# A change to a kernel

A Trainium2 kernel in raw Bass. Each change is traced through the code before it is run; then its result is given, and at the end why.

## The inputs

From the reference program:

~~~python
kernel_name = 'mk_decoder_preln_d1_seqx_r8_ec0aa5'
~~~

The reference program's inputs, by name, type and shape:

~~~text
x: float32 [2, 256, 256]
ctx_2048: float32 [2, 512, 256]
mask_BxS2_bk0: bool [2, 512]
L0_attn_Wq: float32 [256, 256]
L0_attn_bq: float32 [256]
L0_attn_Wk: float32 [256, 256]
L0_attn_bk: float32 [256]
L0_attn_Wv: float32 [256, 256]
L0_attn_bv: float32 [256]
L0_attn_Wo: float32 [256, 256]
L0_attn_bo: float32 [256]
L0_ffn_router_weight: float32 [16, 256]
L0_ffn_router_bias: float32 [16]
L0_ffn_gate_up_proj: float32 [16, 256, 512]
L0_ffn_gate_up_proj_bias: float32 [16, 512]
L0_ffn_down_proj: float32 [16, 256, 256]
L0_ffn_down_proj_bias: float32 [16, 256]
~~~

## The kernel

This version passes the check below. Parts that the changes do not touch are left out, as marked.

~~~python
import math
from contextlib import ExitStack
import concourse.bass as bass
from concourse import mybir
F32 = mybir.dt.float32
F32R = mybir.dt.float32r
BF16 = mybir.dt.bfloat16
U8 = mybir.dt.uint8
ALU = mybir.AluOpType
ACT = mybir.ActivationFunctionType
AX = mybir.AxisListType
P = 128
B, S, D = 2, 256, 256
M = 512
H, DH = 16, 16
E, F = 16, 256
TOP_K = 4
T = B * S
NC = T // P
QC = S // P
KD = D // P
KM = M // P
HG = 4
NG = H // HG
G8 = P // DH
BLK = 3
HP = 32
EPS = 1e-5
ALPHA, LIMIT = 1.702, 7.0
GLU_MAX = LIMIT / (1.0 + math.exp(-ALPHA * LIMIT))
NEG = -1e30
HUGE = 3e38
GU = 2 * F * KD
DW = D * KD
def decoder_layer(nc, x_d, ctx_d, ctxT_d, wqkv_d, wo_d, params_d, rows_d, mask_d, dbias_d, we_d, out_d):
    ctx = ExitStack()
    with ctx:
        def sb(name, shape, dt=F32):
            return ctx.enter_context(nc.sbuf_tensor(name, shape, dt))
        def sem(name):
            return ctx.enter_context(nc.semaphore(name))
        PS = ctx.enter_context(nc.psum_tensor("PS", [P, 8, 512], F32))
        first_use = ExitStack()
        x = first_use.enter_context(nc.sbuf_tensor("x", [P, NC, D], F32))
        ctxT = first_use.enter_context(nc.sbuf_tensor("ctxT", [P, B * KD, M], F32))
        wqkv = first_use.enter_context(nc.sbuf_tensor("wqkv", [P, 3, KD, D], F32))
        first_use.close()
        keys_high0 = sb("keys_high0", [P, KD, M], F32R)
        keys_low = sb("keys_low", [P, B * KD, M], F32R)
        keys_high1 = sb("keys_high1", [P, KD, M], F32R)
        rest_of_wqkv = sb("rest_of_wqkv", [P, KD, D])
        ctx_sb = sb("ctx_sb", [P, B * KM, D])
        wo = sb("wo", [P, KD, D])
        params = sb("params", [P, 4 + 4 * E + KD * E])
        rows = sb("rows", [P, 2 * D + E])
        mask8 = sb("mask8", [P, B * M], U8)
        dbias = sb("dbias", [E, D])
        raw_g = [sb(f"raw_g{i}", [P, GU]) for i in range(2)]
        raw_w = [sb(f"raw_w{i}", [P, DW]) for i in range(2)]
        bq, bk = params[:, 0:2], params[:, 2:4]
        gub = params[:, 4:4 + 4 * E].rearrange("p (e g m) -> p e g m", e=E, g=2)
        routerT = params[:, 4 + 4 * E:].rearrange("p (k e) -> p k e", k=KD)
        bv_b, bo_b, rb_b = rows[:, 0:D], rows[:, D:2 * D], rows[:, 2 * D:]
        ident = sb("ident", [P, P])
        causal = sb("causal", [P, BLK * P])
        headmask = sb("headmask", [P, G8])
        parity = sb("parity", [P, 2])
        warm = sb("warm", [P, 512], BF16)
        half = sb("half", [P, NC])
# ... lines 70 to 75 left out
        kT = sb("kT", [P, KD, T])
        qpar = sb("qpar", [P, KD, 2, T])
        vp = sb("vp", [P, NC, H, HP])
        pr = sb("pr", [P, 2, 2, BLK * P])
        pt = sb("pt", [P, 2, HG, BLK, P])
# ... lines 81 to 118 left out
        score = sb("score", [P, NC, E])
        scoreT = sb("scoreT", [E, T])
        XH = sb("XH", [P, KD, T], F32R)
        XL = sb("XL", [P, KD, T], F32R)
        WHg = [sb(f"WHg{i}", [P, KD, 2, F], F32R) for i in range(2)]
        WLg = [sb(f"WLg{i}", [P, KD, 2, F], F32R) for i in range(2)]
        WHd = [sb(f"WHd{i}", [P, KD, D], F32R) for i in range(2)]
        WLd = [sb(f"WLd{i}", [P, KD, D], F32R) for i in range(2)]
        HH = [sb(f"HH{i}", [P, KD, T], F32R) for i in range(2)]
        HL = [sb(f"HL{i}", [P, KD, T], F32R) for i in range(2)]
        bup1 = sb("bup1", [P, E, 2])
        kh, kl = ([X[0][:, m, :] for m in range(KD)] for X in (HH, HL))
        qh, ql = ([X[1][:, m, :].rearrange("p (r b q) -> p r b q", r=2, b=B) for m in range(KD)] for X in (HH, HL))
        q2 = [qpar[:, m, :, :].rearrange("p r (b c q) -> p r b c q", b=B, c=QC)[:, :, :, QC - 1, :] for m in range(KD)]
        keys_flat = qpar[:, :, :, :].rearrange("p k r t -> p (k r t)")
        pt_flat = pt[:, :, :, :, :].rearrange("p s h c q -> p (s h c q)")
        xp = [keys_flat[:, i * M:(i + 1) * M] for i in range(2)]
        xpt = [keys_flat[:, (2 + i) * M:(3 + i) * M].rearrange("p (c q) -> p c q", q=P) for i in range(2)]
        cth, ctl = [keys_high0[:, :, :], keys_high1[:, :, :]], [keys_low[:, b * KD:(b + 1) * KD, :] for b in range(B)]
        glu, upc, hid = (pt_flat[:, i * KD * T:(i + 1) * KD * T].rearrange("p (m t) -> p m t", m=KD) for i in range(3))
        acc = x3
        qkv_in = [sem(f"w{n}_in") for n in "qkv"]
        x_in = [sem(f"x_in{c}") for c in range(NC)]
        param_in, row_in, ctx_in, ctxT_in, wo_in, mask_in, dbias_in = (
            sem(n) for n in ("param_in", "row_in", "ctx_in", "ctxT_in", "wo_in", "mask_in", "dbias_in"))
        raw_g_in = [sem(f"raw_g_in{i}") for i in range(2)]
# ... lines 145 to 153 left out
        q_done, k_done, v_done = sem("q_done"), sem("k_done"), sem("v_done")
        parity_done, mask_done, causal_done = sem("parity_done"), sem("mask_done"), sem("causal_done")
        sc_done, max_done, exp_done, pT_done = sem("sc_done"), sem("max_done"), sem("exp_done"), sem("pT_done")
        pt_done = [sem(f"pt_done{j}") for j in range(2)]
        av_done, o_done = sem("av_done"), sem("o_done")
# ... lines 159 to 162 left out
        yh_done, yl_done = sem("yh_done"), sem("yl_done")
        xs_done, xbias_done, xexp_done, xpT_done = sem("xs_done"), sem("xbias_done"), sem("xexp_done"), sem("xpT_done")
        xpt_done, xav_done, x3_done = sem("xpt_done"), sem("xav_done"), sem("x3_done")
        xh_done, xl_done = sem("xh_done"), sem("xl_done")
        kh_done, kl_done, qh_done, ql_done = (sem(n) for n in ("kh_done", "kl_done", "qh_done", "ql_done"))
        logit_ps, dlog_done, elog_done, score_done = sem("logit_ps"), sem("dlog_done"), sem("elog_done"), sem("score_done")
        scoreT_ps, scoreT_done, dbias_ps = sem("scoreT_ps"), sem("scoreT_done"), sem("dbias_ps")
        whg_done, wlg_done, whd_done, wld_done = sem("whg_done"), sem("wlg_done"), sem("whd_done"), sem("wld_done")
        gu_done, glu_done, up_done, upc_done = (sem(n) for n in ("gu_done", "glu_done", "up_done", "upc_done"))
        hid_done, hh_done, hl_done, y_done, acc_done = (
            sem(n) for n in ("hid_done", "hh_done", "hl_done", "y_done", "acc_done"))
        out_done = sem("out_done")
        XS_BANK, XT_BANK, XV_BANK = (7, 2, 4, 5), (3, 4, 6, 3), (1, 2, 4, 5)
        NV = 2 * B * NG
        Q_BANK = (2, 7)
        TAIL = 2 * NG + 3
        block = ctx.enter_context(nc.Block())
        def wait(eng, s, value):
            if not isinstance(value, int) or value > 0:
                eng.wait_ge(s, value)
        LAST = E - 1
        LAST_BANK = (6, 6, 7, 0)
        PARTS = [(b, m) for b in range(B) for m in range(KD)]
        def all_experts(eng, body, last):
            for e in (0, 1):
                body(e, e, 0)
            with eng.Fori(1, E // 2 - 1) as pair:
                for slot in (0, 1):
                    body(pair * 2 + slot, slot, pair)
            body(LAST - 1, 0, LAST // 2)
            last()
# ... lines 194 to 196 left out
        def _(sp):
            for c in (0, 2):
                sp.dma_start(x[:, c, :], xv[:, c, :]).then_inc(x_in[c], 16)
            for j in (1, 0, 2):
                sp.dma_start(wqkv[:, j], wqkv_d[:, j]).then_inc(qkv_in[j], 16)
            sp.dma_start(rows[:, :], rows_d.rearrange("(a n) -> a n", a=1).to_broadcast([P, 2 * D + E])).then_inc(row_in, 16)
            for e in range(2):
                sp.dma_start(raw_g[e][:, :], we_d[e, :, 0:GU]).then_inc(raw_g_in[e], 16)
                sp.dma_start(raw_w[e][:, :], we_d[e, :, GU:]).then_inc(raw_w_in[e], 16)
            sp.dma_start(wo[:, :, :], wo_d).then_inc(wo_in, 16)
            sp.dma_start(mask8[:, :], mask_d.rearrange("(a n) -> a n", a=1).to_broadcast([P, B * M])).then_inc(mask_in, 16)
            sp.dma_start(ctxT[:, :, :], ctxT_d).then_inc(ctxT_in, 16)
            sp.dma_start(ctx_sb[:, :, :], ctx_d.rearrange("b (c p) d -> p (b c) d", p=P)).then_inc(ctx_in, 16)
            sp.dma_start(dbias[:, :], dbias_d).then_inc(dbias_in, 16)
            with sp.Fori(1, E // 2) as pair:
                for slot in (0, 1):
                    sp.wait_ge(wlg_done, pair * 2 + slot - 1)
                    expert = we_d[bass.ts(pair * 2 + slot, 1)].rearrange("e p n -> p (e n)")
                    sp.dma_start(raw_g[slot][:, :], expert[:, 0:GU]).then_inc(raw_g_in[slot], 16)
                    sp.wait_ge(wld_done, pair * 2 + slot - 1)
                    sp.dma_start(raw_w[slot][:, :], expert[:, GU:]).then_inc(raw_w_in[slot], 16)
            for c in range(NC):
                sp.wait_ge(acc_done, NC * E + c + 1)
                sp.dma_start(ov[:, c, :], acc[:, c, :]).then_inc(out_done, 16)
            sp.wait_ge(out_done, 16 * NC)
        @block.gpsimd
        def _(pool):
            step = [0]
            def link(ins):
                step[0] += 1
                ins.then_inc(const_step, 1)
                pool.wait_ge(const_step, step[0])
            g = nc.gpsimd
            g.memset(warm[:, :], 0.0).then_inc(warm_done, 1)
# ... lines 231 to 233 left out
            g.affine_select(out=ident[:, :], in_=ident[:, :], compare_op=ALU.not_equal, fill=1.0, base=0,
                            pattern=[[-1, P]], channel_multiplier=1).then_inc(ident_done, 1)
            link(g.memset(headmask[:, :], -DH ** -0.25))
            link(g.affine_select(out=headmask[:, :], in_=headmask[:, :], compare_op=ALU.is_ge, fill=0.0, base=0,
                                 pattern=[[-DH, G8]], channel_multiplier=1))
            g.affine_select(out=headmask[:, :], in_=headmask[:, :], compare_op=ALU.is_ge, fill=0.0, base=DH - 1,
                            pattern=[[DH, G8]], channel_multiplier=-1).then_inc(mask_done, 1)
            link(g.memset(causal[:, :], 0.0))
            for cols in (slice(0, P), slice(2 * P, BLK * P)):
                g.affine_select(out=causal[:, cols], in_=causal[:, cols], compare_op=ALU.is_ge, fill=-NEG, base=0,
                                pattern=[[-1, P]], channel_multiplier=1).then_inc(causal_done, 1)
            g.memset(ones_f[:, :], 1.0)
            g.memset(vp[:, :, :, DH:HP], 1.0)
            def rstds(n):
                chunks = slice((n - 1) % B * QC, (n - 1) % B * QC + QC)
                pool.wait_ge(stat_done, n + 1)
                g.tensor_tensor(rstd[:, chunks], ve[:, chunks], half[:, chunks], ALU.pow).then_inc(rstd_done, 1)
            pool.wait_ge(row_in, 16)
            for c in range(NC):
                pool.wait_ge(x_in[c], 16)
                i = g.tensor_tensor(xb[:, c, :], x[:, c, :], bo_b, ALU.add)
            i.then_inc(xb_done, 1)
            def low_gate_up(e, slot):
                wait(pool, whg_done, e + 1)
                wait(pool, gu_done, (e - 1) * 4)
                g.tensor_tensor(WLg[slot][:, :, :, :].rearrange("p k g f -> p (k g f)"), raw_g[slot][:, :],
                                WHg[slot][:, :, :, :].rearrange("p k g f -> p (k g f)").bitcast(F32), ALU.subtract
                                ).then_inc(wlg_done, 1)
            def low_down(e, slot):
                wait(pool, whd_done, e + 1)
                wait(pool, y_done, (e - 1) * 2)
                g.tensor_tensor(WLd[slot][:, :, :].rearrange("p k d -> p (k d)"), raw_w[slot][:, :],
                                WHd[slot][:, :, :].rearrange("p k d -> p (k d)").bitcast(F32), ALU.subtract
                                ).then_inc(wld_done, 1)
            def low_keys(m):
                pool.wait_ge(kh_done, m + 1)
                g.tensor_tensor(kl[m], kT[:, m, :], kh[m].bitcast(F32), ALU.subtract).then_inc(kl_done, 1)
            def masks():
                def linked(ins):
                    step[0] += 1
                    ins.then_inc(const_step, 1)
                    pool.wait_ge(const_step, step[0])
                pool.wait_ge(mask_in, 16)
                linked(g.tensor_copy(pen[:, :], mask8[:, :]))
                pool.wait_ge(valid_done, B)
                for b in range(B):
                    g.tensor_scalar(pen[:, b * M:(b + 1) * M], pen[:, b * M:(b + 1) * M], valid[:, b:b + 1], -NEG,
                                    ALU.subtract, ALU.mult).then_inc(pen_done, 1)
            def split_router():
                pool.wait_ge(param_in, 16)
                g.tensor_copy(rth, routerT).then_inc(router_high, 1)
                pool.wait_ge(router_high, 1)
                g.tensor_tensor(rtl, routerT, rth.bitcast(F32), ALU.subtract).then_inc(router_low, 1)
            def split_keys(b):
                pool.wait_ge(ctxT_in, 16)
                if b == 1:
                    pool.wait_ge(v_ps, NC)
                raw = ctxT[:, b * KD:(b + 1) * KD, :]
                g.tensor_copy(cth[b], raw).then_inc(cth_done, 1)
                pool.wait_ge(cth_done, b + 1)
                g.tensor_tensor(ctl[b], raw, cth[b].bitcast(F32), ALU.subtract).then_inc(ctl_done, 1)
            def high_gate_up(e):
                pool.wait_ge(raw_g_in[e], 16)
                g.tensor_copy(WHg[e][:, :, :, :].rearrange("p k g f -> p (k g f)"), raw_g[e][:, :]).then_inc(whg_done, 1)
            def high_down(e):
                pool.wait_ge(raw_w_in[e], 16)
                g.tensor_copy(WHd[e][:, :, :].rearrange("p k d -> p (k d)"), raw_w[e][:, :]).then_inc(whd_done, 1)
            low_keys(0)
            low_keys(1)
            high_gate_up(0)
            low_gate_up(0, 0)
            high_down(0)
            low_down(0, 0)
            high_gate_up(1)
            low_gate_up(1, 1)
            split_router()
            split_keys(0)
            masks()
            split_keys(1)
            for n in range(1, 5):
                rstds(n)
            def expert(e, slot, pair):
                if not isinstance(e, int) or e + 2 < E:
                    low_gate_up(e + 2, slot)
                if not isinstance(e, int) or e + 1 < LAST:
                    low_down(e + 1, 1 - slot)
            def last():
                pass
            all_experts(pool, expert, last)
        @block.scalar
        def _(act):
# ... lines 325 to 334 left out
            act.wait_ge(lnT_done, 1)
            a.activation(xT[:, :, 0:S], PS[:, 0, :].rearrange("p (k n) -> p k n", k=KD), ACT.Copy).then_inc(xT_done[0], 1)
            def high_gate_up(e, slot, pair):
                act.wait_ge(raw_g_in[slot], pair * 16 + 16)
                wait(act, gu_done, (e - 1) * 4)
                a.activation(WHg[slot][:, :, :, :].rearrange("p k g f -> p (k g f)"), raw_g[slot][:, :], ACT.Copy
                             ).then_inc(whg_done, 1)
            def high_down(e, slot, pair):
                act.wait_ge(raw_w_in[slot], pair * 16 + 16)
                wait(act, y_done, (e - 1) * 2)
                a.activation(WHd[slot][:, :, :].rearrange("p k d -> p (k d)"), raw_w[slot][:, :], ACT.Copy
                             ).then_inc(whd_done, 1)
            def high_keys(m):
                act.wait_ge(k_done, m + 1)
                a.activation(kh[m], kT[:, m, :], ACT.Copy).then_inc(kh_done, 1)
            def high_queries(m):
                act.wait_ge(q_done, m + 1)
                for r in range(2):
                    i = a.activation(qh[m][:, r], q2[m][:, r], ACT.Copy)
                i.then_inc(qh_done, 1)
            high_keys(0)
            high_queries(0)
            high_keys(1)
            def exps(v):
                for j in range(2):
                    act.wait_ge(max_done, 2 * v + j + 1)
                    if v >= 2:
                        act.wait_ge(pT_done, 2 * v + j - 3)
                    for qc, cols in ((0, slice(0, P)), (1, slice(P, BLK * P))):
                        i = a.activation(pr[:, v % 2, j, cols], masked[:, v % 2, j, cols], ACT.Exp,
                                         bias=nmax[:, v % 2, j, qc:qc + 1], scale=-1.0)
                    i.then_inc(exp_done, 1)
            def context_exp(c):
                act.wait_ge(xbias_done, c + 1)
                a.activation(xp[c % 2], xp[c % 2], ACT.Exp, bias=xbias[:, c:c + 1], scale=xscale[:, c:c + 1],
                             accum_out=xsum[:, c:c + 1]).then_inc(xexp_done, 1)
            def context_take(c):
                act.wait_ge(xpT_done, c + 1)
                if c >= 2:
                    act.wait_ge(xav_done, c - 1)
                a.activation(xpt[c % 2].rearrange("p h q -> p (h q)"), PS[:, XT_BANK[c], :], ACT.Copy
                             ).then_inc(xpt_done, 1)
            def turned(bank, tokens):
                n = tokens.stop - tokens.start
                return PS[:, bank, 0:KD * n].rearrange("p (k n) -> p k n", k=KD)
            def high_tokens(bank, n, tokens, done):
                act.wait_ge(lnT_done, n)
                a.activation(XH[:, :, tokens], turned(bank, tokens), ACT.Copy).then_inc(done, 1)
            for v in range(NV + 2):
                if v == 2:
                    high_queries(1)
                if v == NV - 1:
                    high_tokens(7, 4, slice(0, S), yh_done)
                if v < NV:
                    exps(v)
                if v == NV - 2:
                    w = v - 1
                    act.wait_ge(pT_done, 2 * w + 1)
                    act.wait_ge(av_done, w // 2 - 1)
                    act.wait_ge(pt_done[0], w)
                    a.activation(pt[:, w // 2 % 2, 2 * (w % 2), :, :].rearrange("p c q -> p (c q)"),
                                 PS[:, 2 * (w % 3), 0:BLK * P], ACT.Copy).then_inc(pt_done[0], 1)
                if 1 <= v <= NV:
                    w = v - 1
                    act.wait_ge(pT_done, 2 * w + 2)
                    if w >= 4:
                        act.wait_ge(av_done, w // 2 - 1)
                    a.activation(pt[:, w // 2 % 2, 2 * (w % 2) + 1, :, :].rearrange("p c q -> p (c q)"),
                                 PS[:, 2 * (w % 3) + 1, 0:BLK * P], ACT.Copy).then_inc(pt_done[1], 1)
                if v >= 3 and v % 2 == 1:
                    u = (v - 3) // 2
                    b, hg = divmod(u, NG)
                    act.wait_ge(av_done, u + 1)
                    a.activation(osum[:, hg, b * S:(b + 1) * S], PS[:, 6, 0:S], ACT.Copy).then_inc(o_done, 1)
                if v == TAIL:
                    act.wait_ge(lnT_done, 3)
                    a.activation(attT[:, :, 0:S], turned(7, slice(0, S)), ACT.Copy).then_inc(attT_done[0], 1)
                if v == NV:
                    context_exp(0)
            context_take(0)
            context_exp(1)
            def take_chunk(dst, c, bank, n, done):
                act.wait_ge(lnT_done, n)
                a.activation(dst[:, :, c * P:(c + 1) * P], PS[:, bank, 0:KD * P].rearrange("p (k n) -> p k n", k=KD), ACT.Copy
                             ).then_inc(done, 1)
            take_chunk(attT, 2, 7, 5, attT_done[1])
# ... lines 421 to 435 left out
            a.activation(elog[:, :, :], dlog[:, :, :], ACT.Tanh, scale=0.125).then_inc(elog_done, 1)
            def expert(e, slot, pair):
                def take(m):
                    act.wait_ge(gu_done, e * 4 + (2 * m + 1))
                    wait(act, hid_done, e * 2 + (m - 1))
                    a.activation(glu[:, m, :], PS[:, 2 * m, :], ACT.Gelu_apprx_sigmoid, bias=gub[:, bass.ds(e, 1), 0, m]
                                 ).then_inc(glu_done, 1)
                    act.wait_ge(gu_done, e * 4 + (2 * m + 2))
                    a.activation(upc[:, m, :], PS[:, 2 * m + 1, :], ACT.Identity, bias=bup1[:, bass.ds(e, 1), m]
                                 ).then_inc(up_done, 1)
                def high(m):
                    act.wait_ge(hid_done, e * 2 + (m + 1))
                    wait(act, y_done, (e - 1) * 2)
                    a.activation(HH[slot][:, m, :], hid[:, m, :], ACT.Copy).then_inc(hh_done, 1)
                take(0)
                take(1)
# ... lines 452 to 458 left out
                def take(b, m):
                    half_ = slice(b * S, (b + 1) * S)
                    act.wait_ge(gu_done, LAST * 4 + 2 * m + 1)
                    act.wait_ge(hid_done, LAST * KD)
                    a.activation(glu[:, m, half_], PS[:, 2 * m, half_], ACT.Gelu_apprx_sigmoid, bias=gub[:, LAST, 0, m:m + 1]
                                 ).then_inc(glu_done, 1)
                    act.wait_ge(gu_done, LAST * 4 + 2 * m + 2)
                    a.activation(upc[:, m, half_], PS[:, 2 * m + 1, half_], ACT.Identity, bias=bup1[:, LAST, m:m + 1]
                                 ).then_inc(up_done, 1)
# ... lines 468 to 472 left out
        def _(dve):
            v_ = nc.vector
            step = [0]
            def link(ins):
                step[0] += 1
                ins.then_inc(dve_step, 1)
                dve.wait_ge(dve_step, step[0])
            def row_stats(src, c):
                v_.bn_stats(stats[:, c, :], src[:, c, :]).then_inc(bn_done, 1)
            def variances(n, chunks):
                dve.wait_ge(bn_done, NC + n * QC)
                for c in chunks:
                    i = v_.bn_aggr(mv[:, c, :], stats[:, c, :])
                link(i)
                cs = slice(chunks[0], chunks[-1] + 1)
                v_.tensor_scalar(ve[:, cs], mv[:, cs, 1], EPS, None, ALU.add).then_inc(stat_done, 1)
            def normalise(src, n, chunks):
                dve.wait_ge(rstd_done, n + 1)
                for c in chunks:
                    v_.tensor_scalar(xn[:, c, :], src[:, c, :], mv[:, c, 0:1], rstd[:, c:c + 1], ALU.subtract, ALU.mult
                                     ).then_inc(xn_done, 1)
# ... lines 494 to 498 left out
                i = v_.bn_aggr(mv[:, c, :], stats[:, c, :])
            i.then_inc(stat_done, 1)
            normalise(x, 0, range(NC))
            dve.wait_ge(lnT_done, 2)
            v_.tensor_copy(xT[:, :, S:T], PS[:, 1, :].rearrange("p (k n) -> p k n", k=KD)).then_inc(xT_done[1], 1)
            def take_keys(m):
                dve.wait_ge(k_ps, m + 1)
                v_.tensor_scalar(kT[:, m, :], PS[:, 4 + m, :], bk[:, m:m + 1], DH ** -0.25, ALU.add, ALU.mult
                                 ).then_inc(k_done, 1)
            def take_queries(m):
                dve.wait_ge(q_ps, m + 1)
                for r in range(2):
                    i = v_.tensor_scalar(qpar[:, m, r, :], PS[:, Q_BANK[m], :], bq[:, m:m + 1], parity[:, r:r + 1], ALU.add, ALU.mult)
                i.then_inc(q_done, 1)
            def low_queries(m):
                dve.wait_ge(qh_done, m + 1)
                v_.tensor_tensor(ql[m], q2[m], qh[m].bitcast(F32), ALU.subtract).then_inc(ql_done, 1)
            dve.wait_ge(mask_done, 1)
            v_.tensor_reduce(parity[:, :], headmask[:, :].rearrange("p (i r) -> p r i", r=2), AX.X, ALU.add).then_inc(parity_done, 1)
            dve.wait_ge(parity_done, 1)
            dve.wait_ge(param_in, 16)
            take_keys(0)
            take_queries(0)
            low_queries(0)
            take_keys(1)
            dve.wait_ge(row_in, 16)
            def take_values(b):
                for c in range(b * QC, (b + 1) * QC):
                    dve.wait_ge(v_ps, c // 2 * 2 + 2)
                    v_.tensor_tensor(vp[:, c, :, 0:DH], PS[:, 6 + c // 2, (c % 2) * D:(c % 2 + 1) * D].rearrange("p (h d) -> p h d", d=DH),
                                     bv_b.rearrange("p (h d) -> p h d", d=DH), ALU.add).then_inc(v_done, 1)
            take_values(0)
            def outputs(b, qc, bank):
                dve.wait_ge(back_done, b * QC + qc + 1)
                heads = PS[:, bank, :].rearrange("p (h i) -> p h i", i=HP)
                link(v_.reciprocal(rsum[:, qc, :], heads[:, :, DH]))
                v_.tensor_tensor(att[:, b * QC + qc, :].rearrange("p (h i) -> p h i", i=DH), heads[:, :, 0:DH],
                                 rsum[:, qc, :].unsqueeze(2).to_broadcast([P, H, DH]), ALU.mult).then_inc(att_done, 1)
            def residual(b, j, place):
                dve.wait_ge(proj_done, b * QC + j + 1)
                link(v_.tensor_tensor(x2[:, b * QC + j, :], place, xb[:, b * QC + j, :], ALU.add))
                row_stats(x2, b * QC + j)
            def centre(b):
                cs = slice(b * QC, (b + 1) * QC)
                dve.wait_ge(bn_done, NC + (b + 1) * QC)
                for c in range(b * QC, (b + 1) * QC):
                    i = v_.bn_aggr(mv[:, c, :], stats[:, c, :])
                link(i)
                v_.tensor_scalar(ve[:, cs], mv[:, cs, 1], EPS, None, ALU.add).then_inc(stat_done, 1)
                for c in range(b * QC, (b + 1) * QC):
                    v_.tensor_scalar(xn[:, c, :], x2[:, c, :], mv[:, c, 0:1], None, ALU.subtract).then_inc(xn_done, 1)
            def context_scale(b):
                cs = slice(b * QC, (b + 1) * QC)
                dve.wait_ge(rstd_done, b + 2)
                link(v_.tensor_scalar(xscale[:, cs], rstd[:, cs], D ** -0.5, None, ALU.mult))
            def context_max(c):
                dve.wait_ge(xs_done, c + 1)
                if c >= 2:
                    dve.wait_ge(xpT_done, c - 1)
                link(v_.tensor_tensor_reduce(out=xp[c % 2], in0=PS[:, XS_BANK[c], :], in1=pen[:, c // QC * M:(c // QC + 1) * M],
                                             scale=1.0, scalar=-HUGE, op0=ALU.add, op1=ALU.max, accum_out=xmax[:, c:c + 1]))
                v_.tensor_scalar(xbias[:, c:c + 1], xmax[:, c:c + 1], -1.0, xscale[:, c:c + 1], ALU.mult, ALU.mult
                                 ).then_inc(xbias_done, 1)
            def context_weight(c):
                dve.wait_ge(xexp_done, c + 1)
                link(v_.reciprocal(xrec[:, c:c + 1], xsum[:, c:c + 1]))
                link(v_.tensor_tensor(xrv[:, c:c + 1], xrec[:, c:c + 1], valid[:, c // QC:c // QC + 1], ALU.mult))
            def context_out(c):
                dve.wait_ge(xav_done, c + 1)
                v_.scalar_tensor_tensor(out=x3[:, c, :], in0=PS[:, XV_BANK[c], 0:D], scalar=xrv[:, c:c + 1],
                                        in1=x2[:, c, :], op0=ALU.mult, op1=ALU.add).then_inc(x3_done, 1)
            def context_stats(c):
                dve.wait_ge(x3_done, c + 1)
                row_stats(x3, c)
            def low_tokens(bank, high, n, tokens, done):
                dve.wait_ge(high, n)
                count = tokens.stop - tokens.start
                v_.tensor_tensor(XL[:, :, tokens], PS[:, bank, 0:KD * count].rearrange("p (k n) -> p k n", k=KD),
                                 XH[:, :, tokens].bitcast(F32), ALU.subtract).then_inc(done, 1)
            for v in range(NV + 2):
                if v == 0:
                    dve.wait_ge(causal_done, 2)
                if v < NV:
                    for j in range(2):
                        dve.wait_ge(sc_done, 2 * v + j + 1)
                        if v >= 2:
                            dve.wait_ge(exp_done, 2 * v + j - 3)
# ... lines 586 to 590 left out
                if v == NV - 1:
                    low_tokens(7, yh_done, 1, slice(0, S), yl_done)
                if v == NV:
                    context_scale(0)
# ... lines 595 to 597 left out
                    outputs(0, 1, 7)
                if v == 1:
                    take_queries(1)
                if v == 2:
                    low_queries(1)
                if v == 3:
                    take_values(1)
                if 1 <= v <= NV and v != NV - 2:
                    w = v - 1
                    dve.wait_ge(pT_done, 2 * w + 1)
                    if w >= 4:
                        dve.wait_ge(av_done, w // 2 - 1)
                    v_.tensor_copy(pt[:, w // 2 % 2, 2 * (w % 2), :, :].rearrange("p c q -> p (c q)"),
                                   PS[:, 2 * (w % 3), 0:BLK * P]).then_inc(pt_done[0], 1)
                if v in (5, 6):
                    b = v - 5
                    dve.wait_ge(mask_in, 16)
                    v_.tensor_reduce(valid[:, b:b + 1], mask8[:, b * M:(b + 1) * M], AX.X, ALU.max).then_inc(valid_done, 1)
                if v == TAIL - 1:
                    outputs(0, 0, 7)
                if v == TAIL + 1:
                    dve.wait_ge(xb_done, 1)
                    dve.wait_ge(proj_done, QC)
                    residual(0, 0, PS[:, 7, 0:D])
                if v == TAIL + 2:
# ... lines 623 to 625 left out
            context_max(1)
            v_.tensor_scalar(bup1[:, :, :], gub[:, :, 1, :], 1.0, None, ALU.add)
            for qc in range(QC):
                outputs(1, qc, (5, 0)[qc])
# ... lines 630 to 687 left out
            def weighted_sum(e, slot, chunks):
                for c in chunks:
                    if c % 2 == 0:
                        dve.wait_ge(y_done, e * 2 + (c // 2 + 1))
                    dve.wait_ge(acc_done, e * NC + (c + 1))
                    v_.scalar_tensor_tensor(out=acc[:, c, :], in0=PS[:, 4 + 2 * slot + c // 2, (c % 2) * D:(c % 2 + 1) * D],
                                            scalar=score[:, c, bass.ds(e, 1)], in1=acc[:, c, :], op0=ALU.mult, op1=ALU.add
                                            ).then_inc(acc_done, 1)
            def expert(e, slot, pair):
                def product(m):
                    dve.wait_ge(up_done, e * 2 + (m + 1))
                    v_.tensor_scalar(upc[:, m, :], upc[:, m, :], 1.0 - LIMIT, 1.0 + LIMIT, ALU.max, ALU.min).then_inc(upc_done, 1)
                    dve.wait_ge(glu_done, e * 2 + (m + 1))
                    dve.wait_ge(upc_done, e * 2 + (m + 1))
                    wait(dve, hl_done, e * 2 + (m - 1))
                    v_.scalar_tensor_tensor(out=hid[:, m, :], in0=glu[:, m, :], scalar=GLU_MAX, in1=upc[:, m, :],
                                            op0=ALU.min, op1=ALU.mult).then_inc(hid_done, 1)
                def low(m):
                    dve.wait_ge(hh_done, e * 2 + (m + 1))
                    v_.tensor_tensor(HL[slot][:, m, :], hid[:, m, :], HH[slot][:, m, :].bitcast(F32), ALU.subtract
                                     ).then_inc(hl_done, 1)
# ... lines 709 to 722 left out
            def last():
                first = LAST * KD + 1
                def product(b, m):
                    half_, n = slice(b * S, (b + 1) * S), b * KD + m
                    dve.wait_ge(up_done, first + n)
                    v_.tensor_scalar(upc[:, m, half_], upc[:, m, half_], 1.0 - LIMIT, 1.0 + LIMIT, ALU.max, ALU.min
                                     ).then_inc(upc_done, 1)
                    dve.wait_ge(glu_done, first + n)
                    dve.wait_ge(upc_done, first + n)
                    dve.wait_ge(hl_done, LAST * KD)
                    v_.scalar_tensor_tensor(out=hid[:, m, half_], in0=glu[:, m, half_], scalar=GLU_MAX, in1=upc[:, m, half_],
                                            op0=ALU.min, op1=ALU.mult).then_inc(hid_done, 1)
                for b in range(B):
                    for m in range(KD):
# ... lines 737 to 746 left out
        def _(pe):
            t = nc.tensor
            def transposes(src, b, bank, ready, count):
                for j in range(QC):
                    pe.wait_ge(ready, count - QC + j + 1)
                    for k in range(KD):
                        i = t.transpose(PS[:, bank, (k * 2 + j) * P:(k * 2 + j + 1) * P],
                                        src[:, b * QC + j, k * P:(k + 1) * P], ident[:, :])
                i.then_inc(lnT_done, 1)
            def turn_chunk(src, c, bank):
                for k in range(KD):
                    i = t.transpose(PS[:, bank, k * P:(k + 1) * P], src[:, c, k * P:(k + 1) * P], ident[:, :])
                i.then_inc(lnT_done, 1)
            pe.wait_ge(warm_done, 1)
            def keep_warm(bank, n):
                for _ in range(n):
                    t.matmul(PS[:, bank, :], warm[:, 0:P], warm[:, :], start=True, stop=True)
# ... lines 764 to 767 left out
            def project_heads(j, m, bank, done):
                for b in range(B):
                    pe.wait_ge(xT_done[b], 1)
                    for k in range(KD):
                        i = t.matmul(PS[:, bank, b * S:(b + 1) * S], wqkv[:, j, k, m * P:(m + 1) * P], xT[:, k, b * S:(b + 1) * S],
                                     start=(k == 0), stop=(k == KD - 1))
                i.then_inc(done, 1)
            pe.wait_ge(qkv_in[1], 16)
            project_heads(1, 0, 4, k_ps)
            pe.wait_ge(qkv_in[0], 16)
            project_heads(0, 0, Q_BANK[0], q_ps)
            project_heads(1, 1, 5, k_ps)
            def project_values(b):
                for c in range(b * QC, (b + 1) * QC):
                    for k in range(KD):
                        i = t.matmul(PS[:, 6 + c // 2, (c % 2) * D:(c % 2 + 1) * D], xT[:, k, c * P:(c + 1) * P], wqkv[:, 2, k, :],
                                     start=(k == 0), stop=(k == KD - 1))
                    i.then_inc(v_ps, 1)
            pe.wait_ge(qkv_in[2], 16)
            project_values(0)
            def scores(v):
                u, pair = divmod(v, 2)
                b, hg = divmod(u, NG)
                g, r = divmod(hg, 2)
                if v in (0, 4):
                    pe.wait_ge(kl_done, g + 1)
                    pe.wait_ge(ql_done, g + 1)
                if v == 2:
                    pe.wait_ge(k_done, KD)
                if v >= 3:
                    for j in range(2):
                        pe.wait_ge(pt_done[j], v - 2)
                outs = [PS[:, 2 * (v % 3) + j, :] for j in range(2)]
                tiles = [slice(HP * (2 * pair + j), HP * (2 * pair + j + 1)) for j in range(2)]
                for out, tile in zip(outs, tiles):
                    t.matmul(out[:, 0:P], qpar[tile, g, r, b * S:b * S + P], kT[tile, g, b * S:b * S + P],
                             start=True, stop=True)
                for n, (q, k) in enumerate(((qh, kh), (ql, kh), (qh, kl))):
                    for out, tile in zip(outs, tiles):
                        i = t.matmul(out[:, P:BLK * P], q[g][tile, r, b, :], k[g][tile, b * S:(b + 1) * S],
                                     start=(n == 0), stop=(n == 2))
                        if n == 2:
                            i.then_inc(sc_done, 1)
            def turn(v):
                for j in range(2):
                    pe.wait_ge(exp_done, 2 * v + j + 1)
                    for n in range(BLK):
                        i = t.transpose(PS[:, 2 * (v % 3) + j, n * P:(n + 1) * P], pr[:, v % 2, j, n * P:(n + 1) * P], ident[:, :])
                    i.then_inc(pT_done, 1)
            def values(u):
                b, hg = divmod(u, NG)
                if u % NG == 0:
                    pe.wait_ge(v_done, QC * (b + 1))
                for j in range(2):
# ... lines 822 to 831 left out
            def turn_back(b, qc, bank):
                pe.wait_ge(o_done, (b + 1) * NG)
                for hg in range(NG):
                    i = t.transpose(PS[:, bank, hg * P:(hg + 1) * P], osum[:, hg, b * S + qc * P:b * S + (qc + 1) * P], ident[:, :])
                i.then_inc(back_done, 1)
            def project(b, places):
                for j in range(QC):
                    c = b * QC + j
                    pe.wait_ge(attT_done[b], 1 if b == 0 else j + 1)
                    for k in range(KD):
                        i = t.matmul(places[j], attT[:, k, c * P:(c + 1) * P], wo[:, k, :],
                                     start=(k == 0), stop=(k == KD - 1))
                    i.then_inc(proj_done, 1)
            def context_scores(c):
                b = c // QC
                pe.wait_ge(yl_done, 1 if b == 0 else c)
                pe.wait_ge(ctl_done, b + 1)
                n = 0
                for k in range(KD):
                    for xx, w in ((XH, cth), (XL, cth), (XH, ctl)):
                        i = t.matmul(PS[:, XS_BANK[c], :], xx[:, k, c * P:(c + 1) * P], w[b][:, k, :],
                                     start=(n == 0), stop=(n == 3 * KD - 1))
                        n += 1
                i.then_inc(xs_done, 1)
            def context_turn(c):
                pe.wait_ge(xexp_done, c + 1)
                for j in range(KM):
                    i = t.transpose(PS[:, XT_BANK[c], j * P:(j + 1) * P], xp[c % 2][:, j * P:(j + 1) * P], ident[:, :])
                i.then_inc(xpT_done, 1)
            def context_values(c, blocks=range(KM)):
                pe.wait_ge(xpt_done, c + 1)
                for j in blocks:
                    i = t.matmul(PS[:, XV_BANK[c], 0:D], xpt[c % 2][:, j, :], ctx_sb[:, (c // QC) * KM + j, :],
                                 start=(j == 0), stop=(j == KM - 1))
                if KM - 1 in blocks:
                    i.then_inc(xav_done, 1)
            def logits_of(count, chunks):
                pe.wait_ge(router_low, 1)
                pe.wait_ge(xl_done, count)
                for c in chunks:
                    for k in range(KD):
                        t.matmul(PS[:, 7, c * 2 * E:(c + 1) * 2 * E], XH[:, k, c * P:(c + 1) * P], router_parts[:, k, :],
                                 start=(k == 0), stop=False)
                        i = t.matmul(PS[:, 7, c * 2 * E:c * 2 * E + E], XL[:, k, c * P:(c + 1) * P], rth[:, k, :],
                                     start=False, stop=(k == KD - 1))
                i.then_inc(logit_ps, 1)
            for v in range(NV + 2):
                if v < NV:
                    scores(v)
                if v == 1:
                    project_heads(0, 1, Q_BANK[1], q_ps)
                if v == 3:
                    pe.wait_ge(q_done, KD)
                    project_values(1)
                if v == TAIL:
                    pe.wait_ge(att_done, 1)
                    turn_back(0, 1, 7)
                if v == TAIL + 1:
                    pe.wait_ge(wo_in, 16)
                    project(0, [PS[:, 7, j * D:(j + 1) * D] for j in range(QC)])
                if v == NV - 1:
                    transposes(xn, 0, 7, xn_done, NC + QC)
                if v == NV:
                    context_scores(0)
                if 1 <= v <= NV:
# ... lines 897 to 954 left out
            def turn_scores():
                pe.wait_ge(score_done, 1)
                for c in range(NC):
                    i = t.transpose(PS[0:E, 5, c * P:(c + 1) * P], score[:, c, :], ident[:, :])
                i.then_inc(scoreT_ps, 1)
            def gate_up(e, slot):
                pe.wait_ge(wlg_done, e + 1)
                for m in range(2):
                    for part in range(2):
                        wait(pe, glu_done if part == 0 else up_done, e * 2 + (m - 1))
                        n = 0
                        for k in range(KD):
# ... lines 967 to 986 left out
            def weighted_biases():
                pe.wait_ge(scoreT_done, 1)
                pe.wait_ge(dbias_in, 16)
                for c in range(NC):
                    t.matmul(PS[:, 6 + c // 2, (c % 2) * D:(c % 2 + 1) * D], scoreT[:, c * P:(c + 1) * P], dbias[:, :], start=True, stop=True
                             ).then_inc(dbias_ps, 1)
            def both(e, slot, pair):
                if not isinstance(e, int) or e + 1 < E:
                    gate_up(e + 1, 1 - slot)
                if isinstance(e, int) and e == 0:
                    weighted_biases()
                down(e, slot)
            def last():
                pe.wait_ge(raw_w_in[1], 16 * E // 2)
                weights = raw_w[1][:, :].rearrange("p (k d) -> p k d", k=KD)
                for c in range(NC):
                    if c % QC == 0:
                        pe.wait_ge(hid_done, LAST * KD + (c // QC + 1) * KD)
                        pe.wait_ge(acc_done, LAST * NC - NC + QC + c)
                    for k in range(KD):
                        i = t.matmul(PS[:, LAST_BANK[c], (c % 2) * D:(c % 2 + 1) * D], hid[:, k, c * P:(c + 1) * P],
                                     weights[:, k, :], start=(k == 0), stop=(k == KD - 1))
                    if c >= 1:
                        i.then_inc(y_done, 1)
            all_experts(pe, both, last)
def kernel(**inputs):
# ... lines 1013 to 1016 left out
    def rows_in(w):
        return w.reshape(-1, P, w.shape[-1]).transpose(1, 0, 2)
# ... lines 1019 to 1036 left out
    args = [nc.dram_tensor(n, v.shape, mybir.dt.from_np(v.dtype), kind="ExternalInput").ap() for n, v in arrays.items()]
    out = nc.dram_tensor("out_d", (B, S, D), F32, kind="ExternalOutput").ap()
# ... lines 1039 to 1042 left out
~~~

## The check

Each version is built for the chip and then run in the instruction-level simulator with its race detector on. The run must end, and the outputs must be finite and agree with the reference within bounds. A version can fail by a data race, a semaphore race, a deadlock, NaN or inf, wrong values, a read of memory that it has not written, or a refusal by the build. The simulator fills memory that was never written with NaN and refuses most reads of bytes that still belong to an earlier tile.

## Change 1, to the kernel above

~~~diff
--- before.py
+++ after.py
@@ -32,6 +32,8 @@
 HUGE = 3e38
 GU = 2 * F * KD
 DW = D * KD
+STEPS = 2 * NG
+PARTS3 = 3
 def decoder_layer(nc, x_d, ctx_d, ctxT_d, wqkv_d, wo_d, params_d, rows_d, mask_d, dbias_d, we_d, out_d):
     ctx = ExitStack()
     with ctx:
@@ -45,6 +47,11 @@
         ctxT = first_use.enter_context(nc.sbuf_tensor("ctxT", [P, B * KD, M], F32))
         wqkv = first_use.enter_context(nc.sbuf_tensor("wqkv", [P, 3, KD, D], F32))
         first_use.close()
+        raw_parts = ExitStack()
+        raw_ks, raw_qs = (raw_parts.enter_context(nc.sbuf_tensor(n, [P, STEPS, S], F32)) for n in ("raw_ks", "raw_qs"))
+        raw_parts.close()
+        ks, qs = (sb(n, [P, STEPS, S], F32R) for n in ("ks", "qs"))
+        k_parts, q_parts = (nc.dram_tensor(n, (KD, G8, PARTS3, DH, S), F32, kind="Internal").ap() for n in ("k_parts", "q_parts"))
         keys_high0 = sb("keys_high0", [P, KD, M], F32R)
         keys_low = sb("keys_low", [P, B * KD, M], F32R)
         keys_high1 = sb("keys_high1", [P, KD, M], F32R)
@@ -128,8 +135,10 @@
         HL = [sb(f"HL{i}", [P, KD, T], F32R) for i in range(2)]
         bup1 = sb("bup1", [P, E, 2])
         kh, kl = ([X[0][:, m, :] for m in range(KD)] for X in (HH, HL))
-        qh, ql = ([X[1][:, m, :].rearrange("p (r b q) -> p r b q", r=2, b=B) for m in range(KD)] for X in (HH, HL))
-        q2 = [qpar[:, m, :, :].rearrange("p r (b c q) -> p r b c q", b=B, c=QC)[:, :, :, QC - 1, :] for m in range(KD)]
+        qh, ql = ([X[1][:, m, 0:2 * P].rearrange("p (r q) -> p r q", r=2) for m in range(KD)] for X in (HH, HL))
+        qh1, ql1 = ([X[1][:, m, S:T] for m in range(KD)] for X in (HH, HL))
+        q2 = [qpar[:, m, :, S - P:S] for m in range(KD)]
+        q1 = [qpar[:, m, 0, S:T] for m in range(KD)]
         keys_flat = qpar[:, :, :, :].rearrange("p k r t -> p (k r t)")
         pt_flat = pt[:, :, :, :, :].rearrange("p s h c q -> p (s h c q)")
         xp = [keys_flat[:, i * M:(i + 1) * M] for i in range(2)]
@@ -172,6 +181,8 @@
         hid_done, hh_done, hl_done, y_done, acc_done = (
             sem(n) for n in ("hid_done", "hh_done", "hl_done", "y_done", "acc_done"))
         out_done = sem("out_done")
+        parts_zero, parts_out, parts_done = sem("parts_zero"), sem("parts_out"), sem("parts_done")
+        parts_in = [sem(f"parts_in{m}") for m in range(KD)]
         XS_BANK, XT_BANK, XV_BANK = (7, 2, 4, 5), (3, 4, 6, 3), (1, 2, 4, 5)
         NV = 2 * B * NG
         Q_BANK = (2, 7)
@@ -208,6 +219,19 @@
             sp.dma_start(ctxT[:, :, :], ctxT_d).then_inc(ctxT_in, 16)
             sp.dma_start(ctx_sb[:, :, :], ctx_d.rearrange("b (c p) d -> p (b c) d", p=P)).then_inc(ctx_in, 16)
             sp.dma_start(dbias[:, :], dbias_d).then_inc(dbias_in, 16)
+            sp.wait_ge(parts_zero, 2)
+            for m in range(KD):
+                sp.wait_ge(kl_done, m + 1)
+                for a, part in enumerate((kl[m], kh[m], kh[m])):
+                    sp.dma_start(k_parts[m, :, a], part[:, S:T].bitcast(F32)).then_inc(parts_out, 16)
+                sp.wait_ge(ql_done, 2 * m + 2)
+                for a, part in enumerate((qh1[m], qh1[m], ql1[m])):
+                    sp.dma_start(q_parts[m, :, a], part.bitcast(F32)).then_inc(parts_out, 16)
+                sp.wait_ge(parts_out, (m + 1) * 2 * PARTS3 * 16)
+                for rows_of, parts in ((raw_ks, k_parts), (raw_qs, q_parts)):
+                    for j in range(2):
+                        sp.dma_start(rows_of[64 * j:64 * j + PARTS3 * DH, m * NG:(m + 1) * NG, :],
+                                     parts[m, j * NG:(j + 1) * NG].rearrange("t a d n -> (a d) t n")).then_inc(parts_in[m], 16)
             with sp.Fori(1, E // 2) as pair:
                 for slot in (0, 1):
                     sp.wait_ge(wlg_done, pair * 2 + slot - 1)
@@ -244,6 +268,8 @@
                                 pattern=[[-1, P]], channel_multiplier=1).then_inc(causal_done, 1)
             g.memset(ones_f[:, :], 1.0)
             g.memset(vp[:, :, :, DH:HP], 1.0)
+            g.memset(raw_ks[:, :, :], 0.0).then_inc(parts_zero, 1)
+            g.memset(raw_qs[:, :, :], 0.0).then_inc(parts_zero, 1)
             def rstds(n):
                 chunks = slice((n - 1) % B * QC, (n - 1) % B * QC + QC)
                 pool.wait_ge(stat_done, n + 1)
@@ -298,14 +324,20 @@
             def high_down(e):
                 pool.wait_ge(raw_w_in[e], 16)
                 g.tensor_copy(WHd[e][:, :, :].rearrange("p k d -> p (k d)"), raw_w[e][:, :]).then_inc(whd_done, 1)
+            def take_parts(m):
+                pool.wait_ge(parts_in[m], 4 * 16)
+                for whole, raw in ((ks, raw_ks), (qs, raw_qs)):
+                    g.tensor_copy(whole[:, m * NG:(m + 1) * NG, :], raw[:, m * NG:(m + 1) * NG, :]).then_inc(parts_done, 1)
             low_keys(0)
             low_keys(1)
             high_gate_up(0)
             low_gate_up(0, 0)
             high_down(0)
             low_down(0, 0)
+            take_parts(0)
             high_gate_up(1)
             low_gate_up(1, 1)
+            take_parts(1)
             split_router()
             split_keys(0)
             masks()
@@ -348,10 +380,10 @@
                 act.wait_ge(k_done, m + 1)
                 a.activation(kh[m], kT[:, m, :], ACT.Copy).then_inc(kh_done, 1)
             def high_queries(m):
-                act.wait_ge(q_done, m + 1)
-                for r in range(2):
-                    i = a.activation(qh[m][:, r], q2[m][:, r], ACT.Copy)
-                i.then_inc(qh_done, 1)
+                act.wait_ge(q_done, 2 * m + 1)
+                a.activation(qh[m], q2[m], ACT.Copy).then_inc(qh_done, 1)
+                act.wait_ge(q_done, 2 * m + 2)
+                a.activation(qh1[m], q1[m], ACT.Copy).then_inc(qh_done, 1)
             high_keys(0)
             high_queries(0)
             high_keys(1)
@@ -392,14 +424,14 @@
                     act.wait_ge(pT_done, 2 * w + 1)
                     act.wait_ge(av_done, w // 2 - 1)
                     act.wait_ge(pt_done[0], w)
-                    a.activation(pt[:, w // 2 % 2, 2 * (w % 2), :, :].rearrange("p c q -> p (c q)"),
+                    a.activation(pt[:, w // 2 % 2, w % 2, :, :].rearrange("p c q -> p (c q)"),
                                  PS[:, 2 * (w % 3), 0:BLK * P], ACT.Copy).then_inc(pt_done[0], 1)
                 if 1 <= v <= NV:
                     w = v - 1
                     act.wait_ge(pT_done, 2 * w + 2)
                     if w >= 4:
                         act.wait_ge(av_done, w // 2 - 1)
-                    a.activation(pt[:, w // 2 % 2, 2 * (w % 2) + 1, :, :].rearrange("p c q -> p (c q)"),
+                    a.activation(pt[:, w // 2 % 2, w % 2 + 2, :, :].rearrange("p c q -> p (c q)"),
                                  PS[:, 2 * (w % 3) + 1, 0:BLK * P], ACT.Copy).then_inc(pt_done[1], 1)
                 if v >= 3 and v % 2 == 1:
                     u = (v - 3) // 2
@@ -508,11 +540,13 @@
             def take_queries(m):
                 dve.wait_ge(q_ps, m + 1)
                 for r in range(2):
-                    i = v_.tensor_scalar(qpar[:, m, r, :], PS[:, Q_BANK[m], :], bq[:, m:m + 1], parity[:, r:r + 1], ALU.add, ALU.mult)
+                    i = v_.tensor_scalar(qpar[:, m, r, 0:S], PS[:, Q_BANK[m], 0:S], bq[:, m:m + 1], parity[:, r:r + 1], ALU.add, ALU.mult)
                 i.then_inc(q_done, 1)
+                v_.tensor_scalar(q1[m], PS[:, Q_BANK[m], S:T], bq[:, m:m + 1], -DH ** -0.25, ALU.add, ALU.mult).then_inc(q_done, 1)
             def low_queries(m):
-                dve.wait_ge(qh_done, m + 1)
-                v_.tensor_tensor(ql[m], q2[m], qh[m].bitcast(F32), ALU.subtract).then_inc(ql_done, 1)
+                for n, (low, q, high) in enumerate(((ql[m], q2[m], qh[m]), (ql1[m], q1[m], qh1[m]))):
+                    dve.wait_ge(qh_done, 2 * m + n + 1)
+                    v_.tensor_tensor(low, q, high.bitcast(F32), ALU.subtract).then_inc(ql_done, 1)
             dve.wait_ge(mask_done, 1)
             v_.tensor_reduce(parity[:, :], headmask[:, :].rearrange("p (i r) -> p r i", r=2), AX.X, ALU.add).then_inc(parity_done, 1)
             dve.wait_ge(parity_done, 1)
@@ -607,7 +641,7 @@
                     dve.wait_ge(pT_done, 2 * w + 1)
                     if w >= 4:
                         dve.wait_ge(av_done, w // 2 - 1)
-                    v_.tensor_copy(pt[:, w // 2 % 2, 2 * (w % 2), :, :].rearrange("p c q -> p (c q)"),
+                    v_.tensor_copy(pt[:, w // 2 % 2, w % 2, :, :].rearrange("p c q -> p (c q)"),
                                    PS[:, 2 * (w % 3), 0:BLK * P]).then_inc(pt_done[0], 1)
                 if v in (5, 6):
                     b = v - 5
@@ -791,20 +825,29 @@
                 g, r = divmod(hg, 2)
                 if v in (0, 4):
                     pe.wait_ge(kl_done, g + 1)
-                    pe.wait_ge(ql_done, g + 1)
+                    pe.wait_ge(ql_done, 2 * g + 1)
                 if v == 2:
                     pe.wait_ge(k_done, KD)
+                if v in (2 * NG, 3 * NG):
+                    pe.wait_ge(parts_done, 2 * g + 2)
                 if v >= 3:
                     for j in range(2):
                         pe.wait_ge(pt_done[j], v - 2)
                 outs = [PS[:, 2 * (v % 3) + j, :] for j in range(2)]
-                tiles = [slice(HP * (2 * pair + j), HP * (2 * pair + j + 1)) for j in range(2)]
+                if b == 1:
+                    whole = [slice(64 * j, 64 * j + PARTS3 * DH) for j in range(2)]
+                    t4 = g * NG + pair * 2 + r
+                    for out, tile in zip(outs, whole):
+                        t.matmul(out[:, P:BLK * P], qs[tile, t4, P:S], ks[tile, t4, :], start=True, stop=True)
+                    for out, tile in zip(outs, whole):
+                        t.matmul(out[:, 0:P], qs[tile, t4, 0:P], ks[tile, t4, 0:P], start=True, stop=True).then_inc(sc_done, 1)
+                    return
+                tiles = [slice(HP * (pair + 2 * j), HP * (pair + 2 * j + 1)) for j in range(2)]
                 for out, tile in zip(outs, tiles):
-                    t.matmul(out[:, 0:P], qpar[tile, g, r, b * S:b * S + P], kT[tile, g, b * S:b * S + P],
-                             start=True, stop=True)
+                    t.matmul(out[:, 0:P], qpar[tile, g, r, 0:P], kT[tile, g, 0:P], start=True, stop=True)
                 for n, (q, k) in enumerate(((qh, kh), (ql, kh), (qh, kl))):
                     for out, tile in zip(outs, tiles):
-                        i = t.matmul(out[:, P:BLK * P], q[g][tile, r, b, :], k[g][tile, b * S:(b + 1) * S],
+                        i = t.matmul(out[:, P:BLK * P], q[g][tile, r, :], k[g][tile, 0:S],
                                      start=(n == 0), stop=(n == 2))
                         if n == 2:
                             i.then_inc(sc_done, 1)
@@ -881,7 +924,7 @@
                 if v == 1:
                     project_heads(0, 1, Q_BANK[1], q_ps)
                 if v == 3:
-                    pe.wait_ge(q_done, KD)
+                    pe.wait_ge(q_done, 2 * KD)
                     project_values(1)
                 if v == TAIL:
                     pe.wait_ge(att_done, 1)
~~~

### Trace

1. Hunks in order.
- Constants `STEPS = 2 * NG` = 8 and `PARTS3 = 3`.
- SBUF: `raw_ks`, `raw_qs` (F32, [128, 8, 256]) are opened and closed. Then `ks`, `qs` (F32R, same shape) are allocated, ahead of `keys_high0`. Two Internal DRAM tensors are added.
- Views: `qh`/`ql` shrink to batch 0, `q2` is redefined, and `qh1`/`ql1` and `q1` are added.
- Semaphores `parts_zero`, `parts_out`, `parts_done`, `parts_in[0..1]`.
- SP: DMAs to DRAM and back, between `dbias` and the expert loop.
- Pool: two memsets after the constants, and `take_parts(0)`, `take_parts(1)`.
- Act: `high_queries` split in two, and `pt` head slots changed.
- Vector: `take_queries`, `low_queries` split, and `pt` slot changed.
- PE: waits rescaled, a new batch-1 branch of `scores`, and tiles `pair + 2 * j`.

2. Queries, counts. `take_queries(m)` now increments `q_done` twice, so `high_queries(m)` waits 2m+1 and 2m+2, giving 1, 2 and then 3, 4. `low_queries(m)` waits `qh_done` 1, 2 and 3, 4. PE waits `ql_done` 2g+1 at v = 0 and 4, and `q_done` 2*KD = 4 at v = 3. `take_queries(1)` runs at v = 1 on the Vector side, before that. SP's `sp.wait_ge(ql_done, 2 * m + 2)` is 2 and then 4. These counts agree.

3. Head order. Old tiles at 32*(2*pair+j) went with `pt` slot 2*(w%2)+j. New tiles at 32*(pair+2j) go with slot w%2+2j. Slot equals tile number in both: for pair 1, j 0 the tile is 1 and the slot 1. `pt_done` counts are untouched. The body of `values` is partly left out, but its slot indexing needs no change under this mapping.

4. Batch-1 tiles. For h = 0..7 in chunk m, `raw_ks[64*j : 64*j+48, m*4 + t]` receives head j*4+t. At v with pair, r the code uses t4 = g*4 + pair*2 + r. A 32-row tile pair+2j holds heads 2(pair+2j)+r = 4j + 2*pair + r, so j and t agree. The parts pair up as (kl, qh), (kh, qh), (kh, ql), which is the same three products as before. K = 48 starting at partition 0 or 64 gives distinct row groups, and the outputs lie in banks 2*(v%3) and 2*(v%3)+1, one per row tile, so two row tiles never share a bank.

5. DMA counts. Each m issues 6 DMAs of 16 into `parts_out`: waits of 96 and 192, nothing later for that m in flight at the wait. `parts_in[m]` gets 4 DMAs = 64, matched by `4 * 16`. Both `parts_done` waits are 2 and 4, with two increments per `take_parts`. The source [128, 256] and destination [8, 16, 256] have equal element counts but different ranks. Whether the builder accepts that is not shown, so nothing rests on it.

6. Where do the new buffers lie? `first_use` holds `x` (NC*D*4 = 4096 B), `ctxT` (4*512*4 = 8192 B) and `wqkv` (3*2*256*4 = 6144 B), at offsets 0, 4096 and 12288 of the region, ending at 18432. `first_use.close()` frees them so that later tensors take the same bytes. Before the change, `keys_high0` lay on 0..4096, `keys_low` on 4096..12288, `keys_high1` on 12288..16384 and `rest_of_wqkv` on 16384..18432. That exact fit, the name `rest_of_wqkv` and the wait `if b == 1: pool.wait_ge(v_ps, NC)` confirm the placement.

7. After the change, `raw_ks` takes 0..8192 and `raw_qs` 8192..16384, since they are opened right after `first_use.close()`. `ks` and `qs` then take the same two ranges, so each conversion is in place. Thus `raw_ks` covers all of `x` and half of `ctxT`, and `raw_qs` covers the other half of `ctxT` and the first 4096 B of `wqkv`.

8. Who writes those bytes, and when? Pool runs `g.memset(raw_ks[:, :, :], 0.0).then_inc(parts_zero, 1)` and the `raw_qs` memset straight after `g.memset(vp...)`. The Pool waits printed before them are only `const_step` links. `pool.wait_ge(x_in[c], 16)` comes later, in the `xb` loop. SP meanwhile starts with `sp.dma_start(x[:, c, :], ...)` and then the `wqkv` loads, with no wait in front. Is anything ordering the memset against the `x` DMA? `parts_zero` is waited on only by SP, after the `dbias` load. No edge joins them in either direction.

9. The readers of `x` are exposed too. Vector normalises from `x` (`normalise(x, 0, range(NC))`), and the memset waits for no semaphore of that work. Pool itself adds `x` to `bo_b` after the memset. PE reads `wqkv[:, 0, ...]` and `wqkv[:, 1, ...]` at 12288..16384, which the `raw_qs` memset writes with no wait on `k_ps` or `q_ps`. So writes and reads of the same SBUF bytes are unordered for both memsets.

10. Later consequences. SP's return DMAs at m = 0 overwrite rows of 0..4096 and 8192..12288, and m = 1 the rest. `ctxT` was loaded into 4096..12288, and `split_keys(0)` reads it only after `take_parts(0)` and `take_parts(1)`. The context keys would therefore be damaged even with the first race gone. The SP return DMAs also follow the `ctxT` load with no wait on `ctxT_in`, and the Trainium skill's DMA bandwidth and descriptors page says two DMAs on one queue are not ordered without a semaphore wait.

11. Space. The region grows from 18 KiB to 34 KiB. Lines 70 to 75 and 81 to 118 hold unseen allocations, so the total cannot be formed. A refusal for space stays possible but no printed line shows it.

12. Weighing. The counts, head mapping and batch-1 arithmetic hold. The overlay does not: Pool's zeroing of `raw_ks` and the load of `x` touch the same bytes with no ordering on any schedule, near the start of the run. Damage to `ctxT` comes later and would only show as wrong values. The forecast is that the race detector reports the memset against the `x` (or `wqkv`) accesses first, with a space refusal as the main alternative.

Verdict before the run: it fails with a data race (chance of passing: 3 in 100).

### Result

The version read memory that it had not written, or went out of bounds.

~~~text
RuntimeError: Attempt to read data for sbuf tensor x (id: 6) accessed memory that's potentially conflicting with
  - raw_ks (line 51, 
~~~

## Trying a fix

Steps 7 to 9 found it: the cut message refuses a read of `x` (id: 6) because `raw_ks`, opened at line 51, lies on its bytes. Allocating both part buffers after `rest_of_wqkv` restores the old overlay and also spares `ctxT` and `wqkv`, as step 10 requires.

~~~diff
--- before.py
+++ after.py
@@ -48,4 +48,8 @@
         wqkv = first_use.enter_context(nc.sbuf_tensor("wqkv", [P, 3, KD, D], F32))
         first_use.close()
+        keys_high0 = sb("keys_high0", [P, KD, M], F32R)
+        keys_low = sb("keys_low", [P, B * KD, M], F32R)
+        keys_high1 = sb("keys_high1", [P, KD, M], F32R)
+        rest_of_wqkv = sb("rest_of_wqkv", [P, KD, D])
         raw_parts = ExitStack()
         raw_ks, raw_qs = (raw_parts.enter_context(nc.sbuf_tensor(n, [P, STEPS, S], F32)) for n in ("raw_ks", "raw_qs"))
@@ -53,8 +57,4 @@
         ks, qs = (sb(n, [P, STEPS, S], F32R) for n in ("ks", "qs"))
         k_parts, q_parts = (nc.dram_tensor(n, (KD, G8, PARTS3, DH, S), F32, kind="Internal").ap() for n in ("k_parts", "q_parts"))
-        keys_high0 = sb("keys_high0", [P, KD, M], F32R)
-        keys_low = sb("keys_low", [P, B * KD, M], F32R)
-        keys_high1 = sb("keys_high1", [P, KD, M], F32R)
-        rest_of_wqkv = sb("rest_of_wqkv", [P, KD, D])
         ctx_sb = sb("ctx_sb", [P, B * KM, D])
         wo = sb("wo", [P, KD, D])
~~~

The first 18432 B per partition return to the original overlay, and the part buffers take 18432..34816, shared only between each raw buffer and its in-place conversion. The end of the region stays at 34816 B, so no space is added. The main risk is a hidden second fault: the body of `values` is partly left out, and its waits on `pt_done[j]` may assume the old slots. The printed counts agree, so a pass is likelier. Chance of passing: 74 in 100.

The patched version passed the check.

The pass confirms that the placement was the fault and that the build accepts the region ending at 34816 B; the patched version was not run on a chip. The patch cures the fault, adds no wait and gives up no part of the change. The try's doubt about the slots in `values` rested on left-out lines, and no fault showed there.

## Why change 1 failed

The rule that decides the case is the refusal in the stated check; the message applies it to a read of `x` on bytes that `raw_ks` also takes. The reading instruction is not named, so Pool's addition to `bo_b`, Vector's `normalise(x, 0, range(NC))` and the statistics before it, whose lines are left out, are only likely readers. Before the change, `x`, `ctxT` and `wqkv` shared bytes only with the key buffers and `rest_of_wqkv`, whose printed writes come after the old data is used or convert it in place.

On a chip the failing version would be harmed (not run). Nothing printed orders the memset with the load of `x`, and `take_parts` writes bytes of `ctxT` before `split_keys(0)` reads them. The Trainium skill's architecture overview calls unsynced access to the same memory a real hazard.

The trace in hindsight. Steps 6 to 9 reached the real overlay, with correct sizes. Step 12 went wrong: "The forecast is that the race detector reports the memset against the `x` (or `wqkv`) accesses first". It assumed, without testing it, that the unordered pair would be reported as a race first. The printed code also showed the other case: two differently named tensors on the same bytes, with the `raw_ks` memset ahead of Pool's read of `x` in program order. A refused read should have been weighed against the race. Step 4 also says too much with "the same three products as before": that holds for columns `P:BLK * P`, while columns `0:P` of batch 1 were one product of `qpar` and `kT` before the change. The pass shows that the outputs stay within the bounds.

Step 10 was right that `ctxT` is damaged before it is read, but step 12 says that this damage "would only show as wrong values". The copy that reads `raw = ctxT[:, b * KD:(b + 1) * KD, :]` comes after `ks` and `qs` have been written over it, so the same refusal is likely there (not run). The patched version has neither this overlap nor the `wqkv` one. The space doubt in step 11 is settled: the patched version holds the same 34 KiB region and builds.

To carry over. When new buffers are opened just after a closed allocation scope, add up offsets to see whose bytes they take, and check that their first write on those bytes is, or is ordered after, the last use of the old tensors there, loads included. If the two names differ, weigh a refused read by tensor ownership as well as a reported race.
